# A change to a kernel

A Trainium2 kernel in Tile. Each change is traced through the code before it is run; then its result is given, and at the end why.

## The inputs

From the reference program:

~~~python
kernel_name = 'mk_conv_seq_d2_conv_nchw128_68a323'
~~~

The reference program's inputs, by name, type and shape:

~~~text
x: float32 [4, 128, 128, 128]
L0_conv_ln1_g: float32 [128]
L0_conv_ln1_b: float32 [128]
L0_conv_w_qkv: float32 [128, 384]
L0_conv_w_out: float32 [128, 128]
L0_conv_b_out: float32 [128]
L0_conv_ln2_g: float32 [128]
L0_conv_ln2_b: float32 [128]
L0_conv_w_p0: float32 [128, 256]
L0_conv_b_p0: float32 [256]
L0_conv_dw_k: float32 [256, 1, 5, 5]
L0_conv_bn_g: float32 [256]
L0_conv_bn_b: float32 [256]
L0_conv_w_p2: float32 [256, 128]
L0_conv_b_p2: float32 [128]
L1_conv_w1: float32 [128, 128, 3, 3]
L1_conv_w2: float32 [128, 128, 3, 3]
L1_conv_gamma1: float32 [128]
L1_conv_beta1: float32 [128]
L1_conv_gamma2: float32 [128]
L1_conv_beta2: float32 [128]
~~~

## The kernel

This version passes the check below.

~~~python
from contextlib import ExitStack, nullcontext
import concourse.bass as bass
import concourse.tile as tile
from concourse import bass_isa, mybir
from concourse.masks import make_identity
from concourse._compat import with_exitstack
F32 = mybir.dt.float32
F8 = mybir.dt.float8e4
AF = mybir.ActivationFunctionType
ALU = mybir.AluOpType
AX = mybir.AxisListType
P = 128
HEADS = 4
HD = P // HEADS
RS = 16
STEP = RS - 2
NR = (P - RS) // STEP + 1
NT = RS * RS
RB = 4
LB = 8
NBLK = P // RB
QW = P + 2
LN_EPS = 1e-5
BN_EPS = 1e-5
ROUND = 12582912.0
N_TAPS = 25
MAX_SCORE = 64.0
GR = 16
CW = P // 2
KD = 2 * (GR + 4)
NCK = 8
def row_chunks(start, stop, n=RB):
    return [(r, min(n, stop - r)) for r in range(start, stop, n)]
@with_exitstack
def layers(
    ctx: ExitStack,
    tc: tile.TileContext,
    safe: bool,
    flag: bass.AP,
    x: bass.AP,
    ln1_g: bass.AP,
    ln1_b: bass.AP,
    w_qkv: bass.AP,
    w_out: bass.AP,
    b_out: bass.AP,
    ln2_g: bass.AP,
    ln2_b: bass.AP,
    w_p0: bass.AP,
    b_p0: bass.AP,
    dw_k: bass.AP,
    bn_g: bass.AP,
    bn_b: bass.AP,
    w_p2: bass.AP,
    b_p2: bass.AP,
    w1: bass.AP,
    w2: bass.AP,
    gamma1: bass.AP,
    beta1: bass.AP,
    gamma2: bass.AP,
    beta2: bass.AP,
    out: bass.AP,
):
    nc = tc.nc
    B = x.shape[0]
    PSUM = bass.MemoryType.PSUM
    tag = "s" if safe else "f"
    const = ctx.enter_context(tc.tile_pool(name=f"const_{tag}", bufs=1))
    dram = ctx.enter_context(
        tc.tile_pool(name=f"dram_{tag}", bufs=1, space=bass.MemoryType.DRAM)
    )
    xf_d = [dram.tile([P, P * P], F32, name=f"xf_d{b}") for b in range(B)]
    y2_d = [dram.tile([P + 4, 2, 2 * P, CW], F32, name=f"y2_d{b}") for b in range(B)]
    cv_d = [dram.tile([P // GR, 2 * P, GR * P], F32, name=f"cv_d{b}") for b in range(B)]
    dw_d = dram.tile([2 * NCK, KD, 3, 16 * 32], F32, name="dw_d")
    pad_d = dram.tile([2 * GR + 3, 7, 2 * P], F32, name="pad_d")
    band_d = dram.tile([32, 3, KD, 2 * P], F32, name="band_d")
    c1_d = [dram.tile([P, P * P], F32, name=f"c1_d{b}") for b in range(B - 1)]
    id_d = [dram.tile([P, P * P], F32, name=f"id_d{b}") for b in range(B)]
    def vector(v, name):
        n = v.shape[0] // P
        t = const.tile([P, n], F32, name=name)
        nc.sync.dma_start(out=t, in_=v.rearrange("(h p) -> p h", p=P))
        return t
    nc.scalar.preload_act_table_set("natural_log_exp_and_others")
    ident = const.tile([P, P], F32, name="ident")
    make_identity(nc, ident)
    ones = const.tile([P, HD], F32, name="ones")
    nc.vector.memset(ones, 1.0)
    eps_t = const.tile([P, 1], F32, name="eps_t")
    nc.vector.memset(eps_t, LN_EPS)
    mhalf = const.tile([P, 2], F32, name="mhalf")
    nc.vector.memset(mhalf, -0.5)
    wqkv = const.tile([P, 3 * P], F32, name="wqkv")
    nc.sync.dma_start(out=wqkv, in_=w_qkv)
    g1, b1 = vector(ln1_g, "g1"), vector(ln1_b, "b1")
    wo = const.tile([P, P], F32, name="wo")
    nc.sync.dma_start(out=wo, in_=w_out)
    bo = vector(b_out, "bo")
    g2, b2 = vector(ln2_g, "g2"), vector(ln2_b, "b2")
    wp0 = const.tile([P, 2, P], F32, name="wp0")
    nc.sync.dma_start(out=wp0, in_=w_p0.rearrange("p (h m) -> p h m", h=2))
    bp0 = vector(b_p0, "bp0")
    with (
        tc.tile_pool(name=f"prep_{tag}", bufs=1) as prep,
        tc.tile_pool(name=f"ps_p_{tag}", bufs=1, space=PSUM) as ps_p,
    ):
        center = prep.tile([P, P], F32, name="center")
        nc.vector.tensor_scalar(center, ident, -1.0 / P, None, ALU.add)
        nc.vector.tensor_scalar(wqkv[:, :P], wqkv[:, :P], float(HD) ** -0.5, None, ALU.mult)
        pb = ps_p.tile([P, 8], F32, name="pb")
        qb = const.tile([P, 1], F32, name="qb")
        nc.tensor.matmul(pb[:, 0:1], wqkv[:, :P], b1, start=True, stop=True)
        nc.vector.tensor_copy(qb, pb[:, 0:1])
        bv = prep.tile([P, 1], F32, name="bv")
        nc.tensor.matmul(pb[:, 1:2], wqkv[:, 2 * P :], b1, start=True, stop=True)
        nc.vector.tensor_copy(bv, pb[:, 1:2])
        nc.tensor.matmul(pb[:, 2:3], wo, bv, start=True, stop=True)
        nc.vector.tensor_tensor(bo, pb[:, 2:3], bo, ALU.add)
        for h in range(2):
            nc.tensor.matmul(pb[:, 3 + h : 4 + h], wp0[:, h, :], b2, start=True, stop=True)
        nc.vector.tensor_tensor(bp0, pb[:, 3:5], bp0, ALU.add)
        nc.vector.tensor_scalar(wqkv, wqkv, g1, None, ALU.mult)
        nc.vector.tensor_scalar(wp0, wp0, g2, None, ALU.mult)
        for w in (wqkv, wp0.rearrange("p h m -> p (h m)")):
            n = w.shape[1]
            pw = ps_p.tile([P, 3 * P], F32, name="pw")
            nc.tensor.matmul(pw[:, :n], center, w, start=True, stop=True)
            nc.vector.tensor_copy(w, pw[:, :n])
    quad = const.tile([P, HEADS], F32, name="quad")
    nc.vector.tensor_reduce(quad, ident.rearrange("p (q d) -> p q d", d=32), AX.X, ALU.add)
    bands = [(b, i) for b in range(B) for i in range(NR)]
    units = [(b, 0, P // GR) for b in range(B - 1)] + [(B - 1, g, P // GR // 2) for g in (0, P // GR // 2)]
    st0 = const.tile([P, NCK, 2, 4, len(units), 6], F32, name="st0")
    with ExitStack() as actx:
        pool = lambda name, bufs, **k: actx.enter_context(
            tc.tile_pool(name=f"{name}_{tag}", bufs=bufs, **k)
        )
        xp, rp, yp, op = pool("xp", 3), pool("rp", 2), pool("yp", 2), pool("op", 2)
        y2p, up, cp = pool("y2p", 1), pool("up", 3), pool("cp", 2)
        work, dev, xnp, xfp = pool("work", 1), pool("dev", 2), pool("xnp", 3), pool("xfp", 1)
        att, attn_t = pool("att", 2 if safe else 4), pool("attn_t", 2 if safe else 3)
        rowp = pool("rowp", 4, space=bass.MemoryType.DRAM)
        small, sums = pool("small", 6), pool("sums", 1)
        ps_s, ps_o, ps_m = (pool(n, k, space=PSUM) for n, k in (("ps_s", 1), ("ps_o", 1), ("ps_m", 3)))
        y2t = [[y2p.tile([P, RB, 2, CW], F32, name=f"y2_{h}{n}") for n in range(2)] for h in range(2)]
        stores = []
        xb, xr, yr, qs, kr, ob = {}, {}, {}, {}, {}, {}
        def scratch(n):
            return up.tile([P, 32 * CW], F32, name="u")[:, :n]
        def band_matrices():
            held = {}
            def zeros():
                zero = scratch(2 * 2 * 2 * CW)
                nc.gpsimd.memset(zero, 0.0)
                held["taps"] = taps = scratch(2 * P)[:N_TAPS]
                nc.sync.dma_start(out=taps, in_=dw_k.rearrange("c o i j -> (o i j) c"))
                n = (2 * GR + 3) * 7 * 2 * P // P
                nc.sync.dma_start(
                    out=pad_d.rearrange("y x c -> (y x c)").rearrange("(p n) -> p n", p=P),
                    in_=zero[:, :n],
                )
                held["zero"] = zero
            def edges(b):
                for d in (y2_d[b][0:2], y2_d[b][P + 2 :]):
                    nc.sync.dma_start(
                        out=d.rearrange("r e c x -> (r e c x)").rearrange("(p n) -> p n", p=P),
                        in_=held["zero"],
                    )
            def padded_taps():
                for dy in range(5):
                    nc.sync.dma_start(
                        out=pad_d[GR - 1 + dy, 1:6, :], in_=held["taps"][5 * dy : 5 * dy + 5, :]
                    )
            def by_outputs(ro):
                for eo in range(2):
                    nc.sync.dma_start(
                        out=band_d[2 * ro + eo].rearrange("s (r e) c -> s r (e c)", e=2),
                        in_=bass.AP(
                            pad_d.tensor,
                            pad_d[GR - 1 - ro, 1 - eo, 0:1].offset,
                            [[4 * P, 3], [7 * 2 * P, GR + 4], [1, 4 * P]],
                        ),
                    )
            def load(c, s):
                by_m = scratch(32 * 64)[:KD].rearrange("p (m c) -> p m c", m=32)
                nc.sync.dma_start(
                    out=by_m, in_=band_d[:, s, :, c : c + 64].rearrange("m p c -> p m c")
                )
                held[c, s] = by_m
            def turn(c, s):
                by_c = scratch(32 * 64)[:KD]
                copy = nc.scalar.copy if s % 2 else nc.vector.tensor_copy
                copy(by_c.rearrange("p (c m) -> p m c", m=32), held.pop((c, s)))
                nc.sync.dma_start(
                    out=dw_d[c // 16 : (c + 64) // 16, :, s, :].rearrange("k p n -> p k n"),
                    in_=by_c.rearrange("p (k n) -> p k n", n=16 * 32),
                )
            def several(*steps):
                def run_all():
                    for s in steps:
                        s()
                return run_all
            each = lambda f, args: [lambda a=a: f(*a) for a in args]
            pieces = [(c, s) for c in range(0, 2 * P, 64) for s in range(3)]
            steps = [several(zeros, *each(edges, [(b,) for b in range(B)])), padded_taps]
            for n in range(0, GR, 2):
                steps.append(several(*each(by_outputs, [(ro,) for ro in range(n, n + 2)])))
            steps += [lambda: None]
            for n in range(0, len(pieces) + 2, 2):
                steps.append(
                    several(*each(turn, pieces[max(n - 2, 0) : n]), *each(load, pieces[n : n + 2]))
                )
            return steps
        def quantised(n, w):
            q = const.tile([P, 9, P], F8, name=f"wq{n}")
            ks = const.tile([P, 1], F32, name=f"kscale{n}")
            wq.append(q)
            kscale.append(ks)
            held = {}
            def load():
                held["w"] = scratch(9 * P)
                nc.sync.dma_start(out=held["w"], in_=w)
            def largest():
                am = small.tile([P, 1], F32, name="am")
                nc.vector.tensor_reduce(am, held["w"], AX.X, ALU.max, apply_absolute_value=True)
                held["alpha"] = small.tile([P, 1], F32, name="alpha")
                nc.gpsimd.partition_all_reduce(held["alpha"], am, P, bass_isa.ReduceOp.max)
            def scales():
                alpha = held["alpha"]
                nc.vector.tensor_scalar(alpha, alpha, 1e-12, None, ALU.add)
                nc.vector.tensor_scalar(ks, alpha, 1.0 / 105.0, None, ALU.mult)
                held["ra"] = small.tile([P, 1], F32, name="ra")
                nc.vector.reciprocal(held["ra"], alpha)
            def clip():
                nc.vector.tensor_scalar(held["w"], held["w"], held["ra"], 1.0, ALU.mult, ALU.min)
            def widen():
                nc.vector.tensor_scalar(held["w"], held["w"], -1.0, 7.0, ALU.max, ALU.mult)
            def to_int():
                nc.vector.tensor_scalar(held["w"], held["w"], ROUND, None, ALU.add)
            def to_f8():
                nc.vector.tensor_scalar(
                    q.rearrange("p t o -> p (t o)"), held["w"], ROUND, None, ALU.subtract, saturate=False
                )
            def clip_all():
                scales()
                clip()
            return [load, largest, clip_all, widen, to_int, to_f8]
        def normalise(src, n):
            held = {}
            w = n // 4
            def squares():
                held["sq"] = sq = work.tile([P, LB * P], F32, name="sq")
                nc.scalar.activation(sq[:, :n], src(), AF.Square)
            def variance():
                ps = ps_m.tile([P, 2, 256], F32, name="pm")
                for m, v in enumerate((src(), held.pop("sq"))):
                    for q in range(4):
                        nc.tensor.matmul(
                            ps[32 * q : 32 * q + 32, m, :w], ones, v[:, q * w : (q + 1) * w],
                            start=True, stop=True,
                        )
                held["rstd"] = rstd = dev.tile([P, 256], F32, name="rstd")
                rstd = rstd[:, :w]
                nc.scalar.activation(rstd, ps[:, 0, :w], AF.Square, scale=1.0 / P)
                nc.vector.scalar_tensor_tensor(
                    rstd, ps[:, 1, :w], 1.0 / P, rstd, ALU.mult, ALU.subtract
                )
                nc.vector.tensor_scalar(rstd, rstd, 0.0, None, ALU.max)
            def deviation():
                rstd = held.pop("rstd")[:, :w]
                nc.scalar.activation(rstd, rstd, AF.Ln, bias=eps_t)
                nc.scalar.activation(rstd, rstd, AF.Exp, scale=-0.5)
                held["row"] = row = rowp.tile([4, 256], F32, name="row")
                nc.scalar.dma_start(out=row[:, :w], in_=rstd[0:P:32, :])
            def spread():
                row = held.pop("row")
                held["xn"] = xn = xnp.tile([P, LB * P], F32, name="xn")
                nc.sync.dma_start(
                    out=xn[:, :n].rearrange("p (q w) -> p q w", q=4),
                    in_=bass.AP(row.tensor, row.offset, [[0, P], [256, 4], [1, w]]),
                )
            def scaled():
                xn = held.pop("xn")
                halves = [xn[:, hh * n // 2 : (hh + 1) * n // 2] for hh in range(2)]
                for hh, t in enumerate(halves):
                    nc.vector.tensor_tensor(t, t, src()[:, hh * n // 2 : (hh + 1) * n // 2], ALU.mult)
                return halves
            return squares, variance, deviation, spread, scaled
        def store(out, in_):
            stores.append((out, in_))
        def flush(n):
            for out, in_ in stores[:n]:
                nc.sync.dma_start(out=out, in_=in_)
            del stores[:n]
        def rows_of(t, r, n):
            return t[:, r : r + n, :].rearrange("p r c -> p (r c)")
        def windows(a, n):
            a = a[:, : n * P]
            return bass.AP(a.tensor, a.offset, [a.ap[0], [STEP, NR], [P, n], [1, RS]])
        def load_rows(pool, name, t, r, n):
            b, i = bands[t]
            xt = pool.tile([P, LB * P], F32, name=name)
            nc.sync.dma_start(
                out=xt[:, : n * P].rearrange("p (r c) -> p r c", c=P),
                in_=x[b, :, i * STEP + r : i * STEP + r + n, :],
            )
            return xt
        def row_blocks(t):
            return row_chunks(0 if bands[t][1] == 0 else 2, RS, LB)
        def load_ahead(t, n):
            if t + 1 < len(bands):
                nxt = row_blocks(t + 1)[n]
                xb[t + 1, nxt[0]] = load_rows(xp, "xt", t + 1, *nxt)
        def ln1_begin(t):
            b, i = bands[t]
            qs[t] = yp.tile([P, RS, P], F32, name="q")
            if i:
                nc.gpsimd.tensor_copy(rows_of(qs[t], 0, 2), rows_of(qs[t - 1], RS - 2, 2))
            for held, name in ((yr, "yr"), (kr, "kr")):
                held[t] = yp.tile([P, NR, RS, RS], F32, name=name)
                if i:
                    nc.gpsimd.tensor_copy(
                        held[t][:, :, 0:2, :], held[t - 1][:, :, RS - 2 :, :]
                    )
        def ln1_chunks(t):
            chunks = []
            for at, (r, n) in enumerate(row_blocks(t)):
                held = {}
                squares, variance, deviation, spread, scaled = normalise(lambda r=r, n=n: xb[t, r][:, : n * P], n * P)
                def second(r=r, n=n, at=at, held=held, scaled=scaled):
                    held["xn"] = scaled()
                    load_ahead(t, at)
                    for hh in range(2):
                        nc.gpsimd.tensor_copy(
                            yr[t][:, :, r + hh * n // 2 : r + (hh + 1) * n // 2, :],
                            windows(held["xn"][hh], n // 2),
                        )
                def project(m, hh, r=r, n=n // 2, held=held):
                    r = r + hh * n
                    pm = ps_m.tile([P, 512], F32, name="pm")
                    nc.tensor.matmul(
                        pm[:, : n * P], wqkv[:, m * P : (m + 1) * P], held["xn"][hh],
                        start=True, stop=True,
                    )
                    if m:
                        nc.scalar.copy(kr[t][:, :, r : r + n, :], windows(pm, n))
                    else:
                        nc.scalar.activation(
                            rows_of(qs[t], r, n), pm[:, : n * P], AF.Identity, bias=qb
                        )
                chunks.append(
                    [squares, variance, deviation, spread, second]
                    + [lambda p=project, m=m, hh=hh: p(m, hh) for hh in range(2) for m in range(2)]
                )
            return chunks
        def post_begin(t):
            b, i = bands[t]
            rows = RS if i == NR - 1 else STEP
            o = ob[t]
            if i:
                nc.gpsimd.tensor_tensor(o[:, 0:2, :], o[:, 0:2, :], ob[t - 1][:, RS - 2 :, :], ALU.add)
                nc.gpsimd.tensor_scalar(o[:, 0:2, :], o[:, 0:2, :], 0.5, 1.0, ALU.mult, ALU.mult)
            seam = o[:, :rows, STEP : STEP * NR].rearrange("p r (j c) -> p r j c", c=STEP)[:, :, :, 0:2]
            nc.gpsimd.tensor_scalar(seam, seam, 0.5, 1.0, ALU.mult, ALU.mult)
        def finished(t):
            return row_chunks(0, RS if bands[t][1] == NR - 1 else STEP, LB)
        def fetch(t, n):
            xr[t, n] = load_rows(rp, "xr", t, *finished(t)[n])
        def post_chunks(t):
            b, i = bands[t]
            chunks = []
            for at, (r, n) in enumerate(finished(t)):
                held = {}
                squares, variance, deviation, spread, scaled = normalise(
                    lambda n=n, held=held: held["xf"][:, : n * P], n * P
                )
                def project(hh, r=r, n=n, at=at, held=held):
                    if hh == 0:
                        held["xf"] = xfp.tile([P, LB * P], F32, name="xf")
                    px = slice(hh * n // 2 * P, (hh + 1) * n // 2 * P)
                    pm = ps_m.tile([P, 512], F32, name="pm")
                    po = pm[:, : n // 2 * P]
                    nc.tensor.matmul(po, wo, rows_of(ob[t], r + hh * n // 2, n // 2), start=True, stop=True)
                    nc.vector.scalar_tensor_tensor(
                        held["xf"][:, px], po, bo, xr[t, at][:, px], ALU.add, ALU.add
                    )
                    if hh:
                        store(
                            xf_d[b][:, (i * STEP + r) * P : (i * STEP + r + n) * P],
                            held["xf"][:, : n * P],
                        )
                def second(held=held, scaled=scaled):
                    held["xn"] = scaled()
                def p0(h, hh, r=r, n=n // 2, held=held):
                    row = i * STEP + r + hh * n
                    pm = ps_m.tile([P, 512], F32, name="pm")
                    nc.tensor.matmul(
                        pm[:, : n * P], wp0[:, h, :], held["xn"][hh], start=True, stop=True
                    )
                    y = y2t[h].pop(0)
                    y2t[h].append(y)
                    nc.scalar.activation(
                        y[:, :n],
                        pm[:, : n * P].rearrange("p (r c e) -> p r e c", r=n, e=2),
                        AF.Identity, bias=bp0[:, h : h + 1],
                    )
                    store(
                        y2_d[b][row + 2 : row + n + 2, :, h * P : (h + 1) * P, :].rearrange(
                            "r e p x -> p (r e) x"
                        ),
                        y[:, :n].rearrange("p r e x -> p (r e) x"),
                    )
                chunks.append(
                    [lambda p=project: p(0), lambda p=project: p(1), squares, variance, deviation, spread, second]
                    + [lambda p=p0, h=h, hh=hh: p(h, hh) for hh in range(2) for h in range(2)]
                )
            return chunks
        def conv_steps(n):
            b, g0, ng = units[n]
            nc_ = 32 // ng
            tiles = [(k, jj, c) for k in range(NCK) for jj in range(2) for c in range(0, 8, nc_)]
            steps, U, W = [], {}, {}
            def load(at):
                k, jj, c = tiles[at]
                if c == 0:
                    W[k, jj] = up.tile([P, 3, 8, 32], F32, name="w")
                ut = up.tile([P, 32 * CW], F32, name="u").rearrange(
                    "p (g c x) -> p g c x", g=ng, c=nc_
                )
                U[at] = ut
                for half in range(2):
                    ch = 32 * k + 16 * half + 8 * jj + c
                    if c == 0:
                        nc.sync.dma_start(
                            out=W[k, jj][64 * half : 64 * half + KD].rearrange("p s c m -> p s (c m)"),
                            in_=dw_d[2 * k + half, :, :, 256 * jj : 256 * jj + 256],
                        )
                    for a, z in ((0, GR), (GR, GR + 4)):
                        nc.sync.dma_start(
                            out=ut[64 * half + 2 * a : 64 * half + 2 * z].rearrange(
                                "p g c x -> p g (c x)"
                            ),
                            in_=bass.AP(
                                y2_d[b].tensor,
                                y2_d[b][GR * g0 + a, 0, ch, 0:1].offset,
                                [[2 * P * CW, 2 * (z - a)], [GR * 2 * 2 * P * CW, ng], [1, nc_ * CW]],
                            ),
                        )
            def products(at):
                k, jj, c0 = tiles[at]
                ut, wt = U.pop(at), W[k, jj]
                nj = nc_ // 4
                pc = [ps_m.tile([P, nj, ng, CW], F32, name="pm") for _ in range(2)]
                for j in range(nj):
                    for s, (a, z) in ((1, (0, CW)), (0, (1, CW)), (2, (0, CW - 1))):
                        for half in range(2):
                            hs = slice(64 * half, 64 * half + KD)
                            for q in range(4):
                                c = 4 * j + q
                                nc.tensor.matmul(
                                    pc[half][32 * q : 32 * q + 32, j, :, a:z],
                                    wt[hs, s, c0 + c, :], ut[hs, :, c, a + s - 1 : z + s - 1],
                                    start=(s == 1), stop=(s == 2),
                                )
                for half in range(2):
                    cv = cp.tile([P, nj, ng, CW], F32, name=f"c{half}")
                    nc.scalar.copy(
                        cv.rearrange("p j g x -> p (j g x)"), pc[half].rearrange("p j g x -> p (j g x)")
                    )
                    for j in range(nj):
                        nc.vector.bn_stats(
                            st0[:, k, half, 2 * jj + c0 // 4 + j, n, :], cv[:, j].rearrange("p g x -> p (g x)")
                        )
                        ch = 32 * k + 16 * half + 8 * jj + c0 + 4 * j
                        store(
                            bass.AP(
                                cv_d[b].tensor,
                                cv_d[b][g0, ch, 0:1].offset,
                                [[CW, P], [2 * P * GR * P, ng], [1, CW]],
                            ),
                            cv[:, j],
                        )
            def begin():
                load(0)
                load(1)
            steps.append(begin)
            for at in range(len(tiles)):
                def one(at=at):
                    if at + 2 < len(tiles):
                        load(at + 2)
                    products(at)
                steps.append(one)
            return steps
        def attention(t):
            b, i = bands[t]
            S = {}
            def begin():
                ob[t] = op.tile([P, RS, P], F32, name="ob")
            def queries(j, hs, r=0, n=RS):
                return qs[t][hs, r : r + n, j * STEP : j * STEP + RS]
            def region(src, j):
                return src[t][:, j].rearrange("p r c -> p (r c)")
            def values_in(j):
                pv = ps_m.tile([P, 2, P], F32, name="pm")
                for c in range(2):
                    nc.tensor.matmul(
                        pv[:, c, :], region(yr, j)[:, c * P : (c + 1) * P], wqkv[:, 2 * P :], start=True, stop=True
                    )
                v = attn_t.tile([P, 2, P], F32, name="v")
                nc.scalar.copy(v, pv)
                S["v", j] = v
            def scores(j):
                sc = [ps_s.tile([P, 2, 2, NT], F32, name=f"sc{p}") for p in range(2)]
                for kc in range(2):
                    for h in range(HEADS):
                        hs = slice(h * HD, (h + 1) * HD)
                        nc.tensor.matmul(
                            sc[h // 2][:, h % 2, kc, :].rearrange("p (r c) -> p r c", c=RS),
                            region(kr, j)[hs, kc * P : (kc + 1) * P], queries(j, hs),
                            start=True, stop=True,
                        )
                S["pt", j] = []
                for p in range(2):
                    pt = att.tile([P, 2, 2, NT], F32, name="pt")
                    nc.scalar.activation(pt, sc[p], AF.Exp)
                    S["pt", j].append(pt)
            def halves(j):
                S["sm", j] = []
                for p in range(2):
                    sm = sums.tile([P, 2, NT], F32, name=f"sm{p}")
                    pt = S["pt", j][p]
                    add = nc.vector.tensor_tensor if p else nc.gpsimd.tensor_tensor
                    add(sm, pt[:, :, 0, :], pt[:, :, 1, :], ALU.add)
                    S["sm", j].append(sm)
            def scores_safe(j):
                S["pt", j] = [att.tile([P, 2, 2, NT], F32, name="pt") for p in range(2)]
                qt = attn_t.tile([P, NT], F32, name="rd")
                nc.vector.tensor_copy(
                    qt.rearrange("p (r c) -> p r c", c=RS), queries(j, slice(0, P))
                )
                for h in range(HEADS):
                    hs = slice(h * HD, (h + 1) * HD)
                    sc = ps_s.tile([P, 2, 2, NT], F32, name=f"sc{h % 2}")
                    for c in range(2):
                        nc.tensor.matmul(
                            sc[:, 0, c, :],
                            qt[hs, c * P : (c + 1) * P], region(kr, j)[hs],
                            start=True, stop=True,
                        )
                    nmax = small.tile([P, 2], F32, name="nmax")
                    nc.vector.tensor_reduce(nmax, sc[:, 0], AX.X, ALU.max, negate=True)
                    pr = attn_t.tile([P, 2, NT], F32, name="pr")
                    den = small.tile([P, 2], F32, name="den")
                    for c in range(2):
                        nc.scalar.activation(
                            pr[:, c, :], sc[:, 0, c, :], AF.Exp, bias=nmax[:, c : c + 1],
                            accum_out=den[:, c : c + 1],
                        )
                    nc.vector.reciprocal(den, den)
                    for c in range(2):
                        nc.gpsimd.tensor_scalar(
                            pr[:, c, :], pr[:, c, :], den[:, c : c + 1], 1.0, ALU.mult, ALU.mult
                        )
                    for kc in range(2):
                        for c in range(2):
                            nc.tensor.transpose(
                                sc[:, 1, kc, c * P : (c + 1) * P], pr[:, c, kc * P : (kc + 1) * P], ident
                            )
                    nc.scalar.copy(S["pt", j][h // 2][:, h % 2], sc[:, 1])
            def values(j):
                pt, v = S.pop(("pt", j)), S.pop(("v", j))
                po = ps_o.tile([P, 2, NT], F32, name="po")
                for kc in range(2):
                    for h in range(HEADS):
                        hs = slice(h * HD, (h + 1) * HD)
                        nc.tensor.matmul(
                            po[hs, 0, :], v[:, kc, hs], pt[h // 2][:, h % 2, kc, :],
                            start=(kc == 0), stop=(kc == 1),
                        )
                if not safe:
                    sm = S.pop(("sm", j))
                    for h in range(HEADS):
                        hs = slice(h * HD, (h + 1) * HD)
                        nc.tensor.matmul(
                            po[hs, 1, :], ones, sm[h // 2][:, h % 2, :], start=True, stop=True
                        )
                o, po_ = ob[t], po[:, 0, :].rearrange("p (r c) -> p r c", c=RS)
                new = o[:, :, j * STEP + 2 if j else 0 : j * STEP + RS]
                part = attn_t.tile([P, RS, 2], F32, name="part")
                if safe:
                    nc.vector.tensor_copy(new, po_[:, :, 2 if j else 0 :])
                    if j:
                        nc.vector.tensor_copy(part, po_[:, :, 0:2])
                else:
                    rd = sums.tile([P, NT], F32, name="rd")
                    nc.vector.reciprocal(rd, po[:, 1, :])
                    rd_ = rd.rearrange("p (r c) -> p r c", c=RS)
                    nc.vector.tensor_tensor(new, po_[:, :, 2 if j else 0 :], rd_[:, :, 2 if j else 0 :], ALU.mult)
                    if j:
                        nc.vector.tensor_tensor(part, po_[:, :, 0:2], rd_[:, :, 0:2], ALU.mult)
                if j:
                    seam = o[:, :, j * STEP : j * STEP + 2]
                    nc.gpsimd.tensor_tensor(seam, seam, part, ALU.add)
            begin()
            if safe:
                return scores_safe, lambda j: None, values_in, values
            return scores, halves, values_in, values
        def beside(t):
            one = ln1_chunks(t + 1) if t + 1 < T else []
            two = post_chunks(t - 1) if t else []
            if t >= 2:
                b, i = bands[t - 2]
                if i == NR - 1 and b < B - 1:
                    todo.extend(conv_steps(b))
                    share[0] = -(-len(todo) // (NR if b < B - 2 else 5))
                elif b == B - 1 and i == 4:
                    todo.extend(conv_steps(B - 1))
                    share[0] = -(-len(todo) // 3)
            conv = [todo.pop(0) for _ in range(min(share[0], len(todo)))]
            a1, a2 = one if one else ([None] * 9,) * 2
            b1, b2 = two if two else ([None] * 11,) * 2
            if t == T:
                return [lambda: fetch(t - 1, 1), *b1, *b2, *conv]
            c = [[] for _ in range(NR)]
            for j in sorted((0, 3, 5, 7, 1, 2, 8, 4, 6)[: len(conv)]):
                c[j] = [conv.pop(0)]
            x1 = lambda: fetch(t, 0)
            x2 = (lambda: fetch(t - 1, 1)) if t else None
            return [
                ([], [x2, a1[0], *c[0]], []),
                ([a1[1]], [b1[0], b1[1], *c[1]], [a1[2], b1[2]]),
                ([b1[3]], [a1[3], *c[2]], [b1[4], a2[0]]),
                ([a2[1]], [b1[5], *c[3]], [a1[4], a2[2]]),
                ([], [b1[6], a2[3], a1[5], a1[6], *c[4]], [b2[0], b2[1], b2[2]]),
                ([b2[3]], [a1[7], a1[8], *c[5]], [b2[4], a2[4], b1[7], b1[8]]),
                ([], [b2[5], b1[9], b1[10], *c[6]], [a2[5], a2[6]]),
                ([], [b2[6], x1, a2[7], a2[8]], c[7]),
                ([], [b2[7], b2[8], *c[8]], [b2[9], b2[10]]),
            ]
        def run(steps):
            for s in steps:
                if s:
                    n = len(stores)
                    s()
                    flush(n)
        T = len(bands)
        todo, share = [], [3]
        wq, kscale = [], []
        for pair in zip(quantised(0, w1), quantised(1, w2)):
            todo.append(lambda pair=pair: [s() for s in pair])
        todo += band_matrices()
        for blk in row_blocks(0):
            xb[0, blk[0]] = load_rows(xp, "xt", 0, *blk)
        bng, bnb = vector(bn_g, "bng"), vector(bn_b, "bnb")
        wp2 = const.tile([P, 2, P], F32, name="wp2")
        nc.sync.dma_start(out=wp2, in_=w_p2.rearrange("(h p) m -> p h m", p=P))
        bp2 = vector(b_p2, "bp2")
        ga1, be1 = vector(gamma1, "ga1"), vector(beta1, "be1")
        ga2, be2 = vector(gamma2, "ga2"), vector(beta2, "be2")
        MANUAL = {
            mybir.EngineType.PE, mybir.EngineType.Activation, mybir.EngineType.DVE, mybir.EngineType.SP
        }
        with nullcontext() if safe else tc.manual_schedule(engines=MANUAL):
            ln1_begin(0)
            for steps in zip(*ln1_chunks(0)):
                run(steps)
            last = None
            for t in range(T):
                flush(len(stores))
                scores, halves, values_in, values = attention(t)
                if t + 1 < T:
                    ln1_begin(t + 1)
                for j, side in enumerate(beside(t)):
                    scores(j)
                    if last:
                        last()
                    run(side[0])
                    halves(j)
                    if j == 0 and t:
                        post_begin(t - 1)
                    run(side[1])
                    values_in(j)
                    run(side[2])
                    last = lambda j=j, values=values: values(j)
            last()
            post_begin(T - 1)
            flush(len(stores))
            run(beside(T))
            flush(len(stores))
            run(todo + conv_steps(len(units) - 1))
            flush(len(stores))
    def batchnorm(stats, n, gamma, beta, ks, name):
        mv = const.tile([P, n, 2], F32, name=f"mv{name}")
        for h in range(n):
            nc.vector.bn_aggr(mv[:, h, :], stats[h].rearrange("p c s -> p (c s)"))
        return affine(mv[:, :, 0], mv[:, :, 1], n, gamma, beta, ks, name)
    def affine(mean, var, n, gamma, beta, ks, name):
        rs = const.tile([P, n], F32, name=f"rs{name}")
        if ks is None:
            nc.vector.tensor_scalar(rs, var, BN_EPS, None, ALU.add)
        else:
            nc.vector.tensor_scalar(rs, var, ks, None, ALU.mult)
            nc.vector.tensor_scalar(rs, rs, ks, BN_EPS, ALU.mult, ALU.add)
        nc.gpsimd.tensor_tensor(rs, rs, mhalf[:, :n], ALU.pow)
        scale = const.tile([P, n], F32, name=f"scale{name}")
        nc.vector.tensor_tensor(scale, rs, gamma, ALU.mult)
        if ks is not None:
            nc.vector.tensor_scalar(scale, scale, ks, None, ALU.mult)
        shift = const.tile([P, n], F32, name=f"shift{name}")
        nc.vector.tensor_tensor(shift, mean, scale, ALU.mult)
        nc.vector.tensor_tensor(shift, beta, shift, ALU.subtract)
        return scale, shift
    mv0 = const.tile([P, 2, 2], F32, name="mv0")
    with (
        tc.tile_pool(name=f"bn0_{tag}", bufs=1) as bn0,
        tc.tile_pool(name=f"ps_q_{tag}", bufs=1, space=PSUM) as ps_q,
    ):
        nk = NCK * 2 * 4
        mv = bn0.tile([P, 2, nk], F32, name="mvp")
        flat = st0.rearrange("p k a j n s -> p (k a j) (n s)")
        for k in range(nk):
            nc.vector.bn_aggr(mv[:, :, k], flat[:, k, :])
        sq = bn0.tile([P, nk], F32, name="sqp")
        nc.vector.tensor_tensor(sq, mv[:, 0, :], mv[:, 0, :], ALU.mult)
        nc.vector.tensor_tensor(mv[:, 1, :], mv[:, 1, :], sq, ALU.add)
        all1 = bn0.tile([P, 1], F32, name="all1")
        nc.vector.memset(all1, 1.0 / 32)
        pq = ps_q.tile([P, 2, 2], F32, name="pq")
        for m in range(2):
            ex = bn0.tile([P, nk, 4], F32, name=f"ex{m}")
            for q in range(4):
                nc.vector.tensor_scalar(ex[:, :, q], mv[:, m, :], quad[:, q : q + 1], None, ALU.mult)
            for h in range(2):
                nc.tensor.matmul(
                    pq[:, m, h : h + 1],
                    ex.rearrange("p k q -> p (k q)")[:, h * P : (h + 1) * P], all1,
                    start=True, stop=True,
                )
        nc.vector.tensor_copy(mv0, pq)
        sq0 = bn0.tile([P, 2], F32, name="sq0")
        nc.vector.tensor_tensor(sq0, mv0[:, 0, :], mv0[:, 0, :], ALU.mult)
        nc.vector.tensor_tensor(mv0[:, 1, :], mv0[:, 1, :], sq0, ALU.subtract)
    sc0, sh0 = affine(mv0[:, 0, :], mv0[:, 1, :], 2, bng, bnb, None, "0")
    if not safe:
        with (
            tc.tile_pool(name="prep2", bufs=1) as prep,
            tc.tile_pool(name="ps_p2", bufs=1, space=PSUM) as ps_p,
        ):
            sq = prep.tile([P, 2 * P], F32, name="sq")
            nc.vector.tensor_tensor(sq, wqkv[:, : 2 * P], wqkv[:, : 2 * P], ALU.mult)
            all1 = prep.tile([P, P], F32, name="all1")
            nc.vector.memset(all1, 1.0)
            pn = ps_p.tile([P, 2 * P], F32, name="pn")
            nc.tensor.matmul(pn, all1, sq, start=True, stop=True)
            norm = prep.tile([P, 2 * HEADS], F32, name="norm")
            nc.vector.tensor_reduce(
                norm, pn.rearrange("p (h d) -> p h d", d=HD), AX.X, ALU.add
            )
            mask = prep.tile([P, HEADS], F32, name="mask")
            nc.vector.tensor_reduce(
                mask, ident.rearrange("p (h d) -> p h d", d=HD), AX.X, ALU.add
            )
            qb2 = prep.tile([P, 1], F32, name="qb2")
            nc.vector.tensor_tensor(qb2, qb, qb, ALU.mult)
            nc.vector.tensor_scalar(mask, mask, qb2, None, ALU.mult)
            pq = ps_p.tile([P, HEADS], F32, name="pq")
            nc.tensor.matmul(pq, all1, mask, start=True, stop=True)
            bound = prep.tile([P, HEADS], F32, name="bound")
            nc.vector.tensor_scalar(bound, norm[:, :HEADS], float(P), None, ALU.mult)
            nc.vector.tensor_tensor(bound, pq, bound, ALU.add)
            nc.vector.tensor_tensor(bound, bound, norm[:, HEADS:], ALU.mult)
            top = prep.tile([P, 1], F32, name="top")
            nc.vector.tensor_reduce(top, bound, AX.X, ALU.max)
            nc.vector.tensor_scalar(
                flag, top[0:1, :], MAX_SCORE**2 / (2.0 * P), None, ALU.is_ge
            )
    st1 = const.tile([P, B * NBLK, 6], F32, name="st1")
    st2 = const.tile([P, B * NBLK, 6], F32, name="st2")
    q1p = ctx.enter_context(tc.tile_pool(name="q1p", bufs=1))
    ps_c = ctx.enter_context(tc.tile_pool(name="ps_c", bufs=4, space=PSUM))
    def padded(pool, name):
        q = pool.tile([P, QW, QW], F8, name=name)
        nc.gpsimd.memset(q[:, 0, :], 0.0)
        nc.gpsimd.memset(q[:, QW - 1, :], 0.0)
        nc.gpsimd.memset(q[:, 1 : QW - 1, 0:1], 0.0)
        nc.gpsimd.memset(q[:, 1 : QW - 1, QW - 1 :], 0.0)
        return q
    def conv3x3(q, w, k):
        pc = ps_c.tile([P, RB, P], F32, name="pc")
        for t in range(9):
            dy, dx = divmod(t, 3)
            nc.tensor.matmul(
                pc, w[:, t, :], q[:, k * RB + dy : k * RB + dy + RB, dx : dx + P],
                start=(t == 0), stop=(t == 8),
            )
        return pc
    def stats_of(st, n, pc):
        nc.vector.bn_stats(st[:, n, :], pc.rearrange("p r c -> p (r c)"))
    blocks = [(b, k) for b in range(B) for k in range(NBLK)]
    c1_s = q1p.tile([P, P * P], F32, name="c1_s")
    q1 = [padded(q1p, f"q1_{b}") for b in range(B)]
    with (
        tc.tile_pool(name="ld", bufs=3) as ld,
        tc.tile_pool(name="bw", bufs=2) as bw,
        tc.tile_pool(name="ps_b", bufs=2, space=PSUM) as ps_b,
    ):
        loaded = {}
        def load(n):
            b, k = blocks[n]
            px = slice(k * RB * P, (k + 1) * RB * P)
            cv = ld.tile([P, 2, RB * P], F32, name="cv")
            nc.sync.dma_start(
                out=cv,
                in_=cv_d[b][k // 4].rearrange("(h p) n -> p h n", p=P)[
                    :, :, k % 4 * RB * P : (k % 4 + 1) * RB * P
                ],
            )
            xf = ld.tile([P, RB * P], F32, name="xfl")
            nc.sync.dma_start(out=xf, in_=xf_d[b][:, px])
            loaded[n] = cv, xf
        def first_conv(n):
            b, k = blocks[n]
            px = slice(k * RB * P, (k + 1) * RB * P)
            pc = conv3x3(q1[b], wq[0], k)
            stats_of(st1, n, pc)
            o = bw.tile([P, RB * P], F32, name="c1") if b < B - 1 else c1_s[:, px]
            nc.scalar.copy(o, pc.rearrange("p r c -> p (r c)"))
            if b < B - 1:
                nc.sync.dma_start(out=c1_d[b][:, px], in_=o)
        load(0)
        load(1)
        for n, (b, k) in enumerate(blocks):
            if n + 2 < len(blocks):
                load(n + 2)
            cv, xf = loaded.pop(n)
            ge = bw.tile([P, 2, RB * P], F32, name="ge")
            for h in range(2):
                nc.scalar.activation(
                    ge[:, h, :].rearrange("p (r c e) -> p r e c", r=RB, e=2),
                    cv[:, h, :].rearrange("p (r e c) -> p r e c", r=RB, e=2),
                    AF.Gelu, bias=sh0[:, h : h + 1], scale=sc0[:, h : h + 1],
                )
            nc.scalar.activation(ge, ge, AF.Gelu)
            pb = ps_b.tile([P, RB * P], F32, name="pb")
            for h in range(2):
                nc.tensor.matmul(pb, wp2[:, h, :], ge[:, h, :], start=(h == 0), stop=(h == 1))
            y = ld.tile([P, RB * P], F32, name="y")
            nc.vector.scalar_tensor_tensor(y, pb, bp2, xf, ALU.add, ALU.add)
            nc.sync.dma_start(out=id_d[b][:, k * RB * P : (k + 1) * RB * P], in_=y)
            a = bw.tile([P, RB * P], F32, name="a")
            nc.gpsimd.tensor_scalar(a, y, 1.0, 0.0, ALU.min, ALU.max)
            nc.vector.tensor_scalar(a, a, 15.0, ROUND, ALU.mult, ALU.add)
            nc.vector.tensor_scalar(
                q1[b][:, 1 + k * RB : 1 + (k + 1) * RB, 1 : 1 + P],
                a.rearrange("p (r c) -> p r c", c=P), ROUND, None, ALU.subtract, saturate=False,
            )
            if k:
                first_conv(n - 1)
            if k == NBLK - 1:
                first_conv(n)
    sc1, sh1 = batchnorm([st1], 1, ga1, be1, kscale[0], "1")
    nc.vector.tensor_scalar(sc1, sc1, 15.0, None, ALU.mult)
    nc.vector.tensor_scalar(sh1, sh1, 15.0, None, ALU.mult)
    q2 = [padded(q1p, f"q1_{b}") for b in range(B)]
    ew = ctx.enter_context(tc.tile_pool(name="ew", bufs=3))
    firsts = {}
    def second_conv(n):
        b, k = blocks[n]
        pc = conv3x3(q2[b], wq[1], k)
        stats_of(st2, n, pc)
        if b == B - 1:
            nc.scalar.copy(
                c1_s[:, k * RB * P : (k + 1) * RB * P], pc.rearrange("p r c -> p (r c)")
            )
    def load_first(n):
        b, k = blocks[n]
        px = slice(k * RB * P, (k + 1) * RB * P)
        if b == B - 1:
            firsts[n] = c1_s[:, px]
            return
        firsts[n] = ew.tile([P, RB * P], F32, name="c1l")
        nc.sync.dma_start(out=firsts[n], in_=c1_d[b][:, px])
    load_first(0)
    load_first(1)
    for n, (b, k) in enumerate(blocks):
        if n + 2 < len(blocks):
            load_first(n + 2)
        a = ew.tile([P, RB * P], F32, name="a")
        nc.scalar.activation(a, firsts.pop(n), AF.Relu, bias=sh1, scale=sc1)
        nc.vector.tensor_scalar(a, a, 15.0, ROUND, ALU.min, ALU.add)
        nc.vector.tensor_scalar(
            q2[b][:, 1 + k * RB : 1 + (k + 1) * RB, 1 : 1 + P],
            a.rearrange("p (r c) -> p r c", c=P), ROUND, None, ALU.subtract, saturate=False,
        )
        if k:
            second_conv(n - 1)
        if k == NBLK - 1:
            second_conv(n)
    sc2, sh2 = batchnorm([st2], 1, ga2, be2, kscale[1], "2")
    idt = {}
    def load_id(n):
        b, k = blocks[n]
        t = ew.tile([P, RB * P], F32, name="idt")
        nc.sync.dma_start(out=t, in_=id_d[b][:, k * RB * P : (k + 1) * RB * P])
        idt[n] = t
    order = [m for k in range(NBLK) for m in (*range((B - 1) * k, (B - 1) * (k + 1)), (B - 1) * NBLK + k)]
    load_id(order[0])
    load_id(order[1])
    for at, n in enumerate(order):
        b, k = blocks[n]
        if at + 2 < len(order):
            load_id(order[at + 2])
        if b < B - 1:
            pc = conv3x3(q2[b], wq[1], k).rearrange("p r c -> p (r c)")
        else:
            pc = c1_s[:, k * RB * P : (k + 1) * RB * P]
        z = ew.tile([P, RB * P], F32, name="z")
        nc.scalar.activation(z, pc, AF.Identity, bias=sh2, scale=sc2)
        nc.vector.tensor_tensor(z, z, idt.pop(n), ALU.add)
        nc.sync.dma_start(
            out=out[b, :, k * RB : (k + 1) * RB, :].rearrange("c r w -> c (r w)"), in_=z
        )
def conv_seq_kernel(tc: tile.TileContext, *args: bass.AP):
    nc = tc.nc
    with tc.tile_pool(name="flag", bufs=1) as fp:
        flag = fp.tile([1, 1], mybir.dt.int32, name="flag")
        layers(tc, False, flag, *args)
        large = nc.values_load(flag[0:1, 0:1])
        with tc.If(large > 0):
            layers(tc, True, flag, *args)
_INS = [
    "x", "L0_conv_ln1_g", "L0_conv_ln1_b", "L0_conv_w_qkv", "L0_conv_w_out", "L0_conv_b_out",
    "L0_conv_ln2_g", "L0_conv_ln2_b", "L0_conv_w_p0", "L0_conv_b_p0", "L0_conv_dw_k",
    "L0_conv_bn_g", "L0_conv_bn_b", "L0_conv_w_p2", "L0_conv_b_p2", "L1_conv_w1", "L1_conv_w2",
    "L1_conv_gamma1", "L1_conv_beta1", "L1_conv_gamma2", "L1_conv_beta2",
]
def kernel(**inputs):
    import numpy as _np
    import concourse.bacc as _bacc
    import concourse.tile as _tile
    from concourse import mybir as _mybir
    from concourse.bass_utils import run_bass_kernel_spmd as _run
    nc = _bacc.Bacc("TRN2", target_bir_lowering=False, num_devices=1)
    arrays, args = {}, []
    for name in _INS:
        a = _np.asarray(inputs[name])
        if name in ("L1_conv_w1", "L1_conv_w2"):
            o, i = a.shape[:2]
            a = a.transpose(1, 2, 3, 0).reshape(i, 9 * o)
        a = _np.ascontiguousarray(a)
        arrays[f"in_{name}_dram"] = a
        args.append(nc.dram_tensor(f"in_{name}_dram", a.shape, _mybir.dt.from_np(a.dtype), kind="ExternalInput").ap())
    args.append(nc.dram_tensor("out_0_dram", tuple(inputs["x"].shape), _mybir.dt.float32, kind="ExternalOutput").ap())
    with _tile.TileContext(nc) as tc:
        conv_seq_kernel(tc, *args)
    r = _run(nc, [arrays], core_ids=[0])
    return r.results[0]["out_0_dram"]
~~~

## The check

Each version is built for the chip and then run in the instruction-level simulator with its race detector on. The run must end, and the outputs must be finite and agree with the reference within bounds. A version can fail by a data race, a semaphore race, a deadlock, NaN or inf, wrong values, a read of memory that it has not written, or a refusal by the build. The simulator fills memory that was never written with NaN and refuses most reads of bytes that still belong to an earlier tile. Tile gives a tile its slot at its first write; tiles of one tag take their slots in the order in which the code first writes them, while other ready work may be reordered; a deadlock over slots is found when the kernel is built. The race detector takes semaphore waits and drains, with what follows from them, as order. Queue order serves between TensorE's matmuls and transposes, except in the row-tile case below; on another engine it does not order a compute instruction's write after an earlier compute instruction's read, whatever the distance. It also counts as data races, when nothing orders them, two engines on one PSUM bank and 32-partition quadrant, reads included; two matmuls from different row tiles of one tiling mode into one bank and quadrant; and two Pool instructions in which different Q7 cores both read or both write the same 16 partitions, the cores being counted from each operand's start partition. A wait on an engine's compute instruction covers its earlier compute instructions. Most reads of SBUF or PSUM bytes last written under another tensor's name are refused, padding included.

## Change 1, to the kernel above

~~~diff
--- before.py
+++ after.py
@@ -129,19 +129,22 @@
     quad = const.tile([P, HEADS], F32, name="quad")
     nc.vector.tensor_reduce(quad, ident.rearrange("p (q d) -> p q d", d=32), AX.X, ALU.add)
     bands = [(b, i) for b in range(B) for i in range(NR)]
-    units = [(b, 0, P // GR) for b in range(B - 1)] + [(B - 1, g, P // GR // 2) for g in (0, P // GR // 2)]
+    units = [(b, 0, P // GR) for b in range(B - 1)] + [(B - 1, g, n) for g, n in ((0, 4), (4, 2), (6, 2))]
     st0 = const.tile([P, NCK, 2, 4, len(units), 6], F32, name="st0")
     with ExitStack() as actx:
         pool = lambda name, bufs, **k: actx.enter_context(
             tc.tile_pool(name=f"{name}_{tag}", bufs=bufs, **k)
         )
-        xp, rp, yp, op = pool("xp", 3), pool("rp", 2), pool("yp", 2), pool("op", 2)
+        rp, op = pool("rp", 2), pool("op", 2)
         y2p, up, cp = pool("y2p", 1), pool("up", 3), pool("cp", 2)
         work, dev, xnp, xfp = pool("work", 1), pool("dev", 2), pool("xnp", 3), pool("xfp", 1)
+        rowp = pool("rowp", 4, space=bass.MemoryType.DRAM)
+        small = pool("small", 6)
+        ps_s, ps_o, ps_m = (pool(n, k, space=PSUM) for n, k in (("ps_s", 1), ("ps_o", 1), ("ps_m", 3)))
+        bctx = actx.enter_context(ExitStack())
+        pool = lambda name, bufs: bctx.enter_context(tc.tile_pool(name=f"{name}_{tag}", bufs=bufs))
+        xp, yp, sums = pool("xp", 3), pool("yp", 2), pool("sums", 1)
         att, attn_t = pool("att", 2 if safe else 4), pool("attn_t", 2 if safe else 3)
-        rowp = pool("rowp", 4, space=bass.MemoryType.DRAM)
-        small, sums = pool("small", 6), pool("sums", 1)
-        ps_s, ps_o, ps_m = (pool(n, k, space=PSUM) for n, k in (("ps_s", 1), ("ps_o", 1), ("ps_m", 3)))
         y2t = [[y2p.tile([P, RB, 2, CW], F32, name=f"y2_{h}{n}") for n in range(2)] for h in range(2)]
         stores = []
         xb, xr, yr, qs, kr, ob = {}, {}, {}, {}, {}, {}
@@ -415,26 +418,30 @@
                     + [lambda p=p0, h=h, hh=hh: p(h, hh) for hh in range(2) for h in range(2)]
                 )
             return chunks
-        def conv_steps(n):
+        def weights(wt, k, jj):
+            for half in range(2):
+                nc.sync.dma_start(
+                    out=wt[64 * half : 64 * half + KD].rearrange("p s c m -> p s (c m)"),
+                    in_=dw_d[2 * k + half, :, :, 256 * jj : 256 * jj + 256],
+                )
+        def conv_steps(n, up=up, cp=cp, ahead=2, all_w=None):
             b, g0, ng = units[n]
-            nc_ = 32 // ng
+            nc_ = min(8, 32 // ng)
             tiles = [(k, jj, c) for k in range(NCK) for jj in range(2) for c in range(0, 8, nc_)]
             steps, U, W = [], {}, {}
             def load(at):
                 k, jj, c = tiles[at]
-                if c == 0:
+                if all_w:
+                    W[k, jj] = all_w[k, jj]
+                elif c == 0:
                     W[k, jj] = up.tile([P, 3, 8, 32], F32, name="w")
-                ut = up.tile([P, 32 * CW], F32, name="u").rearrange(
+                    weights(W[k, jj], k, jj)
+                ut = up.tile([P, 32 * CW], F32, name="u")[:, : ng * nc_ * CW].rearrange(
                     "p (g c x) -> p g c x", g=ng, c=nc_
                 )
                 U[at] = ut
                 for half in range(2):
                     ch = 32 * k + 16 * half + 8 * jj + c
-                    if c == 0:
-                        nc.sync.dma_start(
-                            out=W[k, jj][64 * half : 64 * half + KD].rearrange("p s c m -> p s (c m)"),
-                            in_=dw_d[2 * k + half, :, :, 256 * jj : 256 * jj + 256],
-                        )
                     for a, z in ((0, GR), (GR, GR + 4)):
                         nc.sync.dma_start(
                             out=ut[64 * half + 2 * a : 64 * half + 2 * z].rearrange(
@@ -481,13 +488,13 @@
                             cv[:, j],
                         )
             def begin():
-                load(0)
-                load(1)
+                for at in range(ahead):
+                    load(at)
             steps.append(begin)
             for at in range(len(tiles)):
                 def one(at=at):
-                    if at + 2 < len(tiles):
-                        load(at + 2)
+                    if at + ahead < len(tiles):
+                        load(at + ahead)
                     products(at)
                 steps.append(one)
             return steps
@@ -615,12 +622,18 @@
                     share[0] = -(-len(todo) // (NR if b < B - 2 else 5))
                 elif b == B - 1 and i == 4:
                     todo.extend(conv_steps(B - 1))
-                    share[0] = -(-len(todo) // 3)
+                    share[0] = NR
+                elif b == B - 1 and i == 6:
+                    todo.extend(conv_steps(B))
             conv = [todo.pop(0) for _ in range(min(share[0], len(todo)))]
             a1, a2 = one if one else ([None] * 9,) * 2
             b1, b2 = two if two else ([None] * 11,) * 2
             if t == T:
-                return [lambda: fetch(t - 1, 1), *b1, *b2, *conv]
+                c = [todo.pop(0) if todo else None for _ in range(8)]
+                return [
+                    *b1[:4], c[0], b1[4], c[1], c[2], b1[5], c[3], b1[6], *b2[:4], b1[7], b1[8], b2[4],
+                    b1[9], b1[10], c[4], b2[5], c[5], c[6], b2[6], c[7], *b2[7:],
+                ]
             c = [[] for _ in range(NR)]
             for j in sorted((0, 3, 5, 7, 1, 2, 8, 4, 6)[: len(conv)]):
                 c[j] = [conv.pop(0)]
@@ -685,9 +698,19 @@
             last()
             post_begin(T - 1)
             flush(len(stores))
-            run(beside(T))
+            fetch(T - 1, 1)
+            bctx.close()
+            wall = actx.enter_context(tc.tile_pool(name=f"wall_{tag}", bufs=1))
+            tail = actx.enter_context(tc.tile_pool(name=f"tail_{tag}", bufs=4))
+            all_w = {}
+            for n, s in enumerate(beside(T)):
+                if n < 2 * NCK:
+                    k = divmod(n, 2)
+                    all_w[k] = wall.tile([P, 3, 8, 32], F32, name=f"w{n}")
+                    weights(all_w[k], *k)
+                run([s])
             flush(len(stores))
-            run(todo + conv_steps(len(units) - 1))
+            run(todo + conv_steps(len(units) - 1, tail, tail, 4, all_w))
             flush(len(stores))
     def batchnorm(stats, n, gamma, beta, ks, name):
         mv = const.tile([P, n, 2], F32, name=f"mv{name}")
~~~

### Trace

1. Hunks in order.
   - `units`: the last image becomes three units, (0,4), (4,2), (6,2). `st0` grows by one unit.
   - Pools: `xp`, `yp`, `sums`, `att`, `attn_t` move into `bctx`. `rp`, `op`, `rowp`, `small` and the PSUM pools stay in `actx`.
   - `weights` is split out. `conv_steps` takes `up`, `cp`, `ahead`, `all_w`; `nc_` is capped at 8 and the `u` tile is sliced.
   - `begin` and `one` use `ahead`.
   - `beside`: `share[0] = NR` at i == 4, a new extend at i == 6, and a new list with `c` for t == T.
   - Tail: early `fetch(T - 1, 1)`, `bctx.close()`, pools `wall` and `tail`, 16 resident weight tiles, and a last unit with four loads ahead.

2. Shapes for ng = 2. `nc_ = min(8, 16)` = 8, so there are 8·2·1 = 16 tiles, and the slice is 2·8·64 = 1024 of 2048 floats. `nj` = 2 and `pc` is [P,2,2,64], 1 KiB in its own bank. The `st0` index `2 * jj + c0 // 4 + j` runs 0..3. For ng = 4, `nc_` is 8 as before, and for ng = 8 it is 4. The two halves use row tiles starting at 0 and 64 but write separate `pc` tiles, so within one trip no bank is shared across row tiles. Each j finishes its s = 1, 0, 2 chain before the next `start` clears the bits. Shapes hold.

3. Are y2 rows written before each unit reads them? Unit B-1 reads padded rows 0..67, real rows up to 65. It enters at bands[t-2] with i = 4, when rows 0..69 are done and flushed by `flush(len(stores))`. Unit B reads padded 64..99, real up to 97. It enters at i = 6, when rows 0..97 are done. That is exact, and sufficient. The last unit starts after the final flush.

4. Space. Freed in fast mode: xp 12288, yp 53248, sums 5120, att 16384, attn_t 3456, together 90496 bytes. New: wall 16·3072 = 49152, tail `u` 4·8192 = 32768, `c0` and `c1` 8192, together 90112. The tail peak lies 384 bytes below the old one at this level. In safe mode the pools beneath are the same, so its tail has the same peak. `st0` adds 1536 bytes. For B = 4 the sum is about 22.8 KiB const + 97856 + 90496, near 211700 against about 212,800. It fits.

5. Does closing `bctx` leave a user behind? `post_chunks(T-1)` uses `ob` (op), `xr` (rp), `xf`, `sq`, `rstd`, `xn` and `pm`, none of them in `bctx`. `last()` and `post_begin(T - 1)` precede the close. The closed pools are the top of the stack. No dangling tile.

6. Can four slots with `ahead` = 4 deadlock? `one(0)` issues load(4), which needs tile 0's slot, while its reader products(0) is traced later. SP waits for TensorE. TensorE needs only load 0, issued in `begin`. Copy(at) needs a `cv` slot freed by store(at-4), issued on SP after load(at+1). So load(at+4) waits on matmuls(at), these on copy(at-1), and that on store(at-5), which is issued in trip at-4. The chain always goes backwards, so there is a stall and no cycle.

7. Weights. `all_w[k]` has key `divmod(n, 2)`, so n = 0..15 covers (0,0)..(7,1). The list from `beside(T)` has 22 + 8 = 30 entries, so all 16 are loaded before the last unit reads them.

8. Step counts through `todo`. A 16-tile unit has 17 steps (`begin` plus 16), and T = 9B.
   - The unit before the last image has 33 steps, share 7, taken in five trips from T-8 to T-4. `todo` is then empty.
   - t = T-3 (i = 4): 17 are added, share 9, 9 popped, 8 left.
   - t = T-2: 8 popped, none left.
   - t = T-1 (i = 6): `todo.extend(conv_steps(B))` adds 17, 9 are popped (`begin`, one 0..7), 8 left.
   - t = T: bands[T-2] has i = 7, so nothing is added.

9. What happens to the remaining 8? The unchanged line `conv = [todo.pop(0) for _ in range(min(share[0], len(todo)))]` still stands before `if t == T:`. With share 9 and length 8 it pops all eight into `conv`. Next, `c = [todo.pop(0) if todo else None for _ in range(8)]` finds `todo` empty and gives eight None. The new return list names `c[0]`..`c[7]` and never `conv`; the old one ended in `*conv`. `run` skips None. The final `run(todo + conv_steps(...))` has an empty `todo`. So one(8)..one(15) of unit B are never executed, on any schedule.

10. Consequence. Tiles 8..15 are k = 4..7. `products` is the only writer of `st0[:, k, half, ..., n, :]` and of `cv_d[B-1]` for groups 4 and 5 in channels 128..255. In bn0, `nc.vector.bn_aggr(mv[:, :, k], flat[:, k, :])` runs over all 64 flat indices, each read spanning all units. Flat indices 32..63 include the unit-B six-tuple that nothing wrote. `st0` lies in `const`, which the fast pass opens before its other pools, so its bytes belong to no earlier tile. They hold the NaN fill, and no stale-owner refusal applies. Count, mean and variance become NaN, then `mv`, `pq` (a matmul sums over partitions), `mv0`, `sc0`, `sh0`. The later load of `cv_d` reads unwritten DRAM too, but after this.

11. Does the build object? Each `flat[:, k, :]` range has writers from other units, so the tile has a slot and dependencies. U[8] and U[9] are loaded and never read, which blocks nobody: their loads complete, and no later tile waits on `products`. No printed line shows a refusal.

12. Weighing. Space, slots, row ordering and pool closing hold. The dropped eight steps are certain and are met first at the batch statistics, as NaN-filled `st0` entries read by `bn_aggr`. The cause is an unwritten read, which would be G if the simulator named it so; its stated behaviour is a NaN fill, so a NaN on the way is the expected first sign.

Verdict before the run: it produces NaN or inf (chance of passing: 4 in 100).

### Result

The version read memory that it had not written, or went out of bounds.

~~~text
RuntimeError: Attempt to read data for sbuf tensor st0_149 (id: 24) accessed memory that's partially uninitialized
~~~

## Trying a fix

Step 9 found it, and step 10 names the reader: `st0_149` is `st0`, "partially uninitialized" at the unit-B entries for k = 4..7, most likely met by `bn_aggr`. The repair must hand the eight steps already in `conv` to `c`, which the return list interleaves.

~~~diff
--- before.py
+++ after.py
@@ -630,5 +630,5 @@
             b1, b2 = two if two else ([None] * 11,) * 2
             if t == T:
-                c = [todo.pop(0) if todo else None for _ in range(8)]
+                c = conv + [None] * (8 - len(conv))
                 return [
                     *b1[:4], c[0], b1[4], c[1], c[2], b1[5], c[3], b1[6], *b2[:4], b1[7], b1[8], b2[4],
~~~

At t = T, `conv` holds exactly eight steps, one(8) to one(15), so `c` has eight entries and the list keeps its 30, with all 16 weight loads. Every `st0` entry and group of `cv_d` is then written. The new risk is these steps beside the last post chunks: three `pm` slots and two `cv` slots per tag, whose stores flush a step later. The waits run backwards. Reuse of the closed pools' bytes is untested past this point. Chance of passing: 88 in 100.

The patched version passed the check.

The run confirms that handing the steps held in `conv` to the returned list cures the fault; no second fault showed, and the patched version was not run on a chip. The patch cures the fault and gives up no overlap or part of the change. It relies on the count of eight: were `conv` to hold nine, `c[8]` would still be left out of the list.

## Why change 1 failed

The rule is in the check as printed: a version can fail by a read of memory that it has not written. Before the change, `*conv` in the list returned at t = T guarded against such a drop: whatever the unchanged line popped was also run.

The fault would also reach a chip (not run): the code leaves those statistics and half the channels of two row groups uncomputed, so batch norm would use leftover bytes.

The trace in hindsight. The cause was reached, but the predicted first sign was wrong. Step 9 decided it, and step 10 followed the dropped steps to `st0`.

False, step 10: "Count, mean and variance become NaN". The message shows the read of `st0` itself refused. False, step 12: "a NaN on the way is the expected first sign", for the same reason. False, step 4: "In safe mode the pools beneath are the same". `scores_safe` also takes `nmax` and `den` from `small`, so that pool is larger in safe mode; the space still sufficed, since the patched version was built.

These numbers recount: in fast mode 90496 bytes freed against 90112 new, 30 list entries, 17 steps with 9 popped and 8 left, flat indices 32 to 63. Since the patched version passes, the doubts over space, the pool close, four loads ahead and the row order are settled for the check. Step 11 asked only whether the build objects; the refusal came at run time, in keeping with it.

To carry over. When a change makes a scheduling list draw from a queue in a new way, check that every item an earlier unchanged line pops still reaches the emitted list. Then count the items in the last trips, and follow any dropped one to the buffer only it writes.
